# A change to a kernel

A Trainium2 kernel in raw Bass. Each change is traced through the code before it is run; then its result is given, and at the end why.

## The inputs

From the reference program:

~~~python
kernel_name = 'mk_seq_postln_d2_jaxref_r8_ff1b58'
~~~

The reference program's inputs, by name, type and shape:

~~~text
L0_attn_x: float32 [2, 512, 512]
L0_attn_wq: float32 [512, 4096]
L0_attn_wk: float32 [512, 1024]
L0_attn_wv: float32 [512, 1024]
L0_attn_wo: float32 [4096, 512]
L0_ffn_w1: float32 [1792, 512]
L0_ffn_mean_w1: float32 [1792, 512]
L0_ffn_w2: float32 [512, 1792]
L0_ffn_mean_w2: float32 [512, 1792]
L0_ffn_w3: float32 [1792, 512]
L0_ffn_mean_w3: float32 [1792, 512]
L1_attn_Wq: float32 [512, 512]
L1_attn_Wk: float32 [128, 512]
L1_attn_Wv: float32 [128, 512]
L1_attn_Wo: float32 [512, 512]
L1_ffn_Wg: float32 [1376, 512]
L1_ffn_Wu: float32 [1376, 512]
L1_ffn_Wd: float32 [512, 1376]
L1_ffn_ag: float32 [1376]
L1_ffn_au: float32 [1376]
L1_ffn_ad: float32 [512]
~~~

## The kernel

This version passes the check below. Parts that the changes do not touch are left out, as marked.

~~~python
import math
from contextlib import ExitStack
import numpy as np
import concourse.bass as bass
from concourse import mybir
F32 = mybir.dt.float32
F32R = mybir.dt.float32r
ALU = mybir.AluOpType
ACT = mybir.ActivationFunctionType
AX = mybir.AxisListType
P = 128
D = 512
DC = D // P
BATCH, SEQ = 2, 512
TOK = BATCH * SEQ
TT = TOK // P
QT = SEQ // P
KVH0, G0, HD0 = 8, 4, 128
SCALE0 = float(HD0) ** -0.5
WQ0, WK0, WV0, WO0 = 0, 2048, 2560, 3072
WCOLS = 5120
KVH1, G1, HD1 = 8, 4, 16
SCALE1 = 0.25
# ... lines 24 to 30 stand in the diff
INT0, INT1 = 1792, 1376
NT0 = INT0 // P
NT1 = -(-INT1 // P)
# ... lines 34 to 36 left out
DROPPED = -1.6e38
TAKEN = -3.0e38
EPS = 1e-5
SPLIT_PASSES = ((0, 0), (0, 1), (1, 0))
def build_kernel(nc, x, attn0_w, ffn0_w, mean_w, attn1_w, ffn1_w, ad_rows, quant, consts, rope0, rope1, out):
    ctx = ExitStack()
    with ctx:
        def sem(name):
            return ctx.enter_context(nc.semaphore(name))
        with nc.sbuf_tensor("XT", [P, 8192], F32R) as XT:
            pass
        XT1 = ctx.enter_context(nc.sbuf_tensor("XT1", [P, 4096], F32R))
        SG = ctx.enter_context(nc.sbuf_tensor("SG", [P, 8192], mybir.dt.bfloat16))
        AF = ctx.enter_context(nc.sbuf_tensor("AF", [P, 19300], F32))
        with nc.sbuf_tensor("AR", [P, 25600], F32R) as AR:
            pass
        AR1 = ctx.enter_context(nc.sbuf_tensor("AR1", [P, 10240], F32R))
        BF = ctx.enter_context(nc.sbuf_tensor("BF", [P, 15360], F32))
        PS = ctx.enter_context(nc.psum_tensor("PS", [P, 8, 512], F32))
        scr = nc.dram_tensor("rope_scratch", (BATCH, 5, 2, P, SEQ), F32, kind="Internal").ap()
        def f32(view):
            return view.bitcast(F32)
        y = AF[:, 0:4096].rearrange("p (t d) -> p t d", t=TT)
        ident = AF[:, 4096:4224]
# ... lines 61 to 73 left out
        base = 4608
# ... lines 75 to 106 left out
        hT = AR[:, 6144:10240].rearrange("p (r s k) -> p r s k", r=2, s=2)
        W1 = {"q": AR1[:, 0:4096].rearrange("p (s h c k) -> p s h c k", s=2, h=4, c=DC),
              "k": AR1[:, 4096:5120].rearrange("p (s c k) -> p s c k", s=2, c=DC),
# ... lines 110 to 116 stand in the diff
        S1 = [AF[:, base:base + 8192].rearrange("p (h k) -> p h k", h=16),
# ... lines 118 to 149 stand in the diff
        s_x = sem("s_x")
        s_out = sem("s_out")
        def wait(eng, s, v):
            if isinstance(v, int) and v <= 0:
                return
            eng.wait_ge(s, v)
        def mm3(dst, lhs, rhs, n, flags=True, more=False, first=True):
# ... lines 157 to 166 left out
        def turn_pe(pe, k):
            for t in range(TT):
                pe.wait_ge(T["fed"], TT * k + t + 1)
                wait(pe, T["low"], TT * k + t - 1 if t >= 2 else TT * k)
# ... lines 171 to 173 left out
            pe.wait_ge(T["low"], TT * (k + 1))
        def turn_act(act, k):
            for t in range(TT):
                act.wait_ge(T["turned"], TT * k + t + 1)
                nc.scalar.activation(xT[:, 0, :, t * P:(t + 1) * P],
                                     PS[:, t % 2, :].rearrange("p (c k) -> p c k", c=DC),
                                     ACT.Copy).then_inc(T["high"], 1)
        def turn_dve(dve, k, t):
            dve.wait_ge(T["high"], TT * k + t + 1)
            nc.vector.tensor_tensor(xT[:, 1, :, t * P:(t + 1) * P],
                                    PS[:, t % 2, :].rearrange("p (c k) -> p c k", c=DC),
                                    f32(xT[:, 0, :, t * P:(t + 1) * P]), ALU.subtract).then_inc(T["low"], 1)
        def norm_stats(dve, k, place, t, sem_added, n_added):
            dve.wait_ge(sem_added, n_added)
            nc.vector.bn_stats(stats[:, t, :], y[:, t, :]).then_inc(N["stats"], 1)
            dve.wait_ge(N["stats"], TT * (k - 1) + place + 1)
            nc.vector.bn_aggr(mv[:, t, :], stats[:, t, :]).then_inc(N["aggr"], 1)
        def norm_dve(dve, k, turns=True, meanwhile=lambda: None):
            a, v = TT * (k - 1), 6 * (k - 1)
            dve.wait_ge(N["aggr"], a + TT)
            nc.vector.tensor_scalar(var, mv[:, :, 1], EPS, None, ALU.add).then_inc(N["var"], 1)
# ... lines 195 to 202 left out
            nc.vector.tensor_scalar(nwt, nwt, -0.5, 1.5, ALU.mult, ALU.add).then_inc(N["var"], 1)
# ... lines 204 to 206 left out
            for t in range(TT):
                nc.vector.tensor_scalar(y[:, t, :], y[:, t, :], mv[:, t, 0:1], rstd[:, t:t + 1],
                                        ALU.subtract, ALU.mult).then_inc(T["fed"], 1)
# ... lines 210 to 226 left out
        def w_piece(kind, h, layer1=False):
            if layer1:
                src, dst = w_piece(kind, h)
# ... lines 230 to 237 left out
        def split_hi(act, A, kind, g, h=0):
            src, dst = w_piece(kind, h, A is not A0)
# ... lines 240 to 250 left out
        def split_lo(pool, A, kind, g, h=0):
            src, dst = w_piece(kind, h, A is not A0)
# ... lines 253 to 256 left out
        def upcoming(g, u, last_group):
            b, j = u // QT, (u + 1) % QT
            step = 1 if j > 0 else 2
# ... lines 260 to 311 left out
        def pe_attn0(pe):
            def body(g, first, last_group):
                for u in range(NU):
# ... lines 315 to 320 left out
                    for h in range(G0):
                        dst = PS[:, h // 2, (h % 2) * 256 + lo * P:(h % 2) * 256 + 256]
# ... lines 323 to 378 left out
        def act_attn0(act):
# ... lines 380 to 397 left out
            def mean_abs(g, s):
                act.wait_ge(A0["mean_d"], 6 * g + s + 1)
                wait(act, A0["mean_sum"], 6 * (g - 1) + s + 1 + 1)
                nc.scalar.activation(mch[:, s % 2, 0, :], mch[:, s % 2, 0, :], ACT.Abs,
                                     accum_out=part[:, s:s + 1]).then_inc(A0["mean_abs"], 1)
# ... lines 403 to 417 left out
            def body(g, first, last_group):
                for u in range(NU):
# ... lines 420 to 431 left out
                    for h in range(G0):
                        sl = Sm[:, u % 2, h, k0 * P:256]
                        last = nc.scalar.activation(sl, sl, ACT.Exp, bias=negmax[:, h:h + 1], scale=SCALE0,
                                                    accum_out=rsum[:, h:h + 1])
# ... lines 436 to 455 left out
        def pool_attn0(pool):
# ... lines 457 to 459 left out
            def pnorm(n, i):
# ... lines 461 to 506 left out
        def dve_attn0(dve):
# ... lines 508 to 548 left out
            def body(g, first, last_group):
                for u in range(NU):
# ... lines 551 to 560 left out
                    src = PS[:, 0:2, :].rearrange("p a (h k) -> p (a h) k", h=2)[:, :, k0 * P:256]
# ... lines 562 to 699 left out
        def ffn_sign(act, F, j, s):
            act.wait_ge(F["d"], j + 1)
            nc.scalar.activation(raww[:, s, 0], raww[:, s, 0], ACT.Sign).then_inc(F["sign"], 1)
        def ffn_w13_hi(act, F, j, s):
            act.wait_ge(F["w"], j + 1)
            wait(act, F["gate"], 2 * (j - 1))
            nc.scalar.activation(W13[:, s, 0].rearrange("p m c k -> p (m c k)"), raww[:, s, 0, 0:1024],
                                 ACT.Copy).then_inc(F["w13_hi"], 1)
# ... lines 708 to 714 left out
        def act_ffn(act, F, nt, diff):
# ... lines 716 to 720 left out
            def w2_hi(j, s):
                wait(act, F["down"], TT * (j - 1))
                nc.scalar.activation(W2[:, s, 0], raww[:, s, 0, 1024:1536], ACT.Copy).then_inc(F["w2_hi"], 1)
            def silu(j, b, tile_scale):
                act.wait_ge(F["gate"], 2 * j + b + 1)
                wait(act, F["h"], 2 * (j - 1) + b + 1)
                nc.scalar.activation(sg[:, b], PS[:, 2 * b, :], ACT.Silu, scale=tile_scale).then_inc(F["silu"], 1)
            def h_hi(j, s, b):
                act.wait_ge(F["h"], 2 * j + b + 1)
                wait(act, F["down"], TT * (j - 1))
                nc.scalar.activation(hT[:, s, 0, b * SEQ:(b + 1) * SEQ], hh[:, b], ACT.Copy).then_inc(F["h_hi"], 1)
# ... lines 732 to 746 left out
        def dve_ffn(dve, F, nt, diff, k):
# ... lines 748 to 759 left out
            def yadd(j, t):
                dve.wait_ge(F["down"], TT * j + t + 1)
                nc.vector.tensor_tensor(y[:, t, :], PS[:, 4 + t % 4, :], y[:, t, :], ALU.add).then_inc(F["yadd"], 1)
# ... lines 763 to 777 left out
        def pe_ffn(pe, F, nt):
# ... lines 779 to 792 left out
            def body(j, s, first):
                gate(j, s, 0)
                gate(j, s, 1)
                if not first:
                    down(j - 1, 1 - s)
# ... lines 798 to 805 stand in the diff
        NB = 2 * TT
        TILES1 = [0, 1, 2, 3, 5, 6, 7, 4]
        def tile_of(x):
            n = x // 2
            i = TILES1[n] % QT if x < NB else 0
            return n, i, x % 2, (i + 1) * P
        def before(x):
# ... lines 813 to 818 stand in the diff
            assert NT0 % 2 == 0 and WO0 == 2 * FCOLS
            sp.wait_ge(F0["w2_lo"], NT0 - 1)
            sp.dma_start(raw[:, 0:WO0], attn1_w[:, 0:WO0]).then_inc(A1["raw_qkv"], 16)
            sp.wait_ge(F0["yadd"], TT * NT0)
# ... lines 823 to 829 stand in the diff
                sp.wait_ge(R1["lo"], r + 1)
                for s in range(2):
                    sp.dma_start(scr[b, j, s], f32(rq[:, r % 2, s, :])).then_inc(A1[f"stored{r % 2}"], 16)
# ... lines 833 to 853 stand in the diff
                b, j = r // 5, r % 5
                if j < 4:
# ... lines 856 to 864 left out
                    continue
                pe.wait_ge(A1["wv_lo"], 1)
# ... lines 867 to 885 stand in the diff
                for kb in range(i + 1):
                    tn = tcount(x, q, kb)
                    wait(pe, A1["pt"], tn - 1)
                    for h in range(G1):
# ... lines 890 to 895 left out
            def product(x, q, kb):
                n, i, hf, W = tile_of(x)
                tn = tcount(x, q, kb)
                kv = 4 * hf + q
                pe.wait_ge(A1["pt"], tn + 1)
                if kv == 0 and kb == 0:
                    pe.wait_ge(A1["vz"], n // QT + 1)
# ... lines 903 to 906 left out
            def project(n):
                pe.wait_ge(A1["wo_lo"], 1)
                pe.wait_ge(A1["o_lo"], n + 1)
                wait(pe, A1["yadd"], n)
                mm3(PS[:, 7, :], lambda a, c: OT1[:, a, c, :], lambda m, c: W1["o"][:, m, c, :], G1)\
# ... lines 912 to 917 stand in the diff
                    project((xp - 1) // 2)
                if 0 <= xp < NB and tile_of(xp)[1] > 0:
                    pe.wait_ge(A1["cut"], before(xp) + 1)
                    nc.tensor.matmul(PS[:, 7, 0:1], ones, flag_row, start=True, stop=True)\
# ... lines 922 to 934 left out
        def act_attn1(act):
            split_hi(act, A1, "o", 0)
            def swap(r):
                src = PS[:, 6 + r % 2, :]
# ... lines 939 to 941 left out
                nc.scalar.activation(qs[64:128, r % 2, :], src[0:64, :], ACT.Copy).then_inc(R1["swap"], 1)
            swap(0)
            for r in range(NI):
# ... lines 945 to 948 left out
                nc.scalar.activation(rq[:, r % 2, 0, :], rot, ACT.Copy).then_inc(R1["hi"], 1)
                t = r - 2
                if t < 0:
                    continue
# ... lines 953 to 977 stand in the diff
                n, i, hf, W = tile_of(x)
                act.wait_ge(A1["nmax"], x + 1)
                un = 4 * x + q
                if un >= 2:
                    xx, qq = (x, q - 2) if q >= 2 else (x - 1, q + 2)
                    act.wait_ge(A1["turned"], tcount(xx, qq, tile_of(xx)[1]) + 1)
                for h in range(G1):
                    hd = 4 * q + h
                    kw = {} if i > 0 else {"accum_out": rsum1[:, hd:hd + 1]}
# ... lines 987 to 1010 stand in the diff
                    n = (x - 3) // 2
                    act.wait_ge(A1["pv"], tcount(x - 1, 0, 0))
# ... lines 1013 to 1036 stand in the diff
            for k in ("k", "v", "o"):
                split_lo(pool, A1, k, 0)
            pool.wait_ge(A1["tables"], 16)
# ... lines 1040 to 1042 left out
            def norm(x, q):
                n, i, hf, W = tile_of(x)
                pool.wait_ge(A1["rinv"], 4 * x + q + 1)
# ... lines 1046 to 1068 stand in the diff
            dve.wait_ge(A1["tables"], 16)
            def cos(r):
                dve.wait_ge(R1["swap"], r + 1)
# ... lines 1072 to 1074 left out
            for r in range(NI):
# ... lines 1076 to 1079 left out
                v.tensor_tensor(rot, tcos, qs[:, r % 2, :], ALU.add).then_inc(R1["rot"], 1)
                if r + 1 < NI:
                    cos(r + 1)
                dve.wait_ge(R1["hi"], r + 1)
                v.tensor_tensor(rq[:, r % 2, 1, :], rot, f32(rq[:, r % 2, 0, :]), ALU.subtract)\
# ... lines 1085 to 1095 stand in the diff
                dve.wait_ge(A1["tiny"], tiny[0])
            def evac(x, q):
                n, i, hf, W = tile_of(x)
                if x >= 2:
                    dve.wait_ge(A1["exp"], 4 * (x - 2) + q + 1)
# ... lines 1101 to 1116 stand in the diff
                    return
                N = stat_keys(i)
                dve.wait_ge(A1["stat"], 16 * before(x) + 16)
                me, mo, ve, vo = (stat6[:, :, k] for k in (1, 4, 2, 5))
                step(v.tensor_tensor(st["msum"], me, mo, ALU.add))
# ... lines 1122 to 1130 left out
                step(v.tensor_scalar(st["step"], st["spread"], ztab[:, i - 1:i], None, ALU.mult))
                step(v.tensor_scalar(st["nslope"], st["spread"], ztab[:, 2 + i:3 + i], None, ALU.mult))
                v.scalar_tensor_tensor(st["nthr"][:, x % 2], st["msum"], -0.5, st["step"], ALU.mult, ALU.add)\
                    .then_inc(A1["thr"], 1)
            def update(x, r):
# ... lines 1136 to 1142 stand in the diff
                    step(v.tensor_tensor(st["drop"], before_a, a, ALU.subtract))
                    step(v.tensor_tensor(st["scaled"], st["step"], st["drop"], ALU.mult))
                    step(v.scalar_tensor_tensor(st["scaled"], st["nslope"], PRIOR, st["scaled"], ALU.mult, ALU.add))
                    step(v.tensor_tensor(st["square"], st["drop"], st["drop"], ALU.mult))
                    step(v.tensor_scalar(st["square"], st["square"], PRIOR, None, ALU.add))
                    step(v.reciprocal(st["square"], st["square"]))
                    step(v.tensor_tensor(st["scaled"], st["scaled"], st["square"], ALU.mult))
                    step(v.tensor_scalar(st["err"], a, aim, None, ALU.subtract))
                    step(v.tensor_tensor(st["step"], st["scaled"], st["err"], ALU.mult))
# ... lines 1152 to 1193 stand in the diff
                step(v.tensor_copy(flag_int, PS[0:1, 7, 0:1]))
                good = dve.value_load(flag_int)
# ... lines 1196 to 1202 stand in the diff
                            v.max(best[:, h, 0:8], wk)
                            dve.drain()
                            v.match_replace(wk, best[:, h, 0:8], wk, TAKEN)
# ... lines 1206 to 1212 left out
                v.tensor_copy(flag_row, flag_row).then_inc(A1["tau"], 1)
            def final(x, q):
                n, i, hf, W = tile_of(x)
                dve.wait_ge(A1["exp"], 4 * x + q + 1)
                if i > 0:
                    for h in range(4 * q, 4 * q + 4):
                        pr = P1[:, q % 2, h % 4, 0:W]
                        last = v.scalar_tensor_tensor(pr, S1[x % 2][:, h, 0:W], st["tau"][:, x % 2, h:h + 1], pr,
                                                      ALU.is_ge, ALU.mult, accum_out=rsum1[:, h:h + 1])
                    last.then_inc(A1["final"], 1)
                    dve.wait_ge(A1["final"], 4 * before(x) + q + 1)
                v.reciprocal(rinv1[:, 4 * q:4 * q + 4], rsum1[:, 4 * q:4 * q + 4]).then_inc(A1["rinv"], 1)
            for x in range(-1, NB + 2):
                xp = x - 1
# ... lines 1227 to 1250 stand in the diff
                        dve.wait_ge(A1["pv"], tcount(xp, 0, 0))
                    dve.wait_ge(A1["tiny"], 1)
                    dst = Vz.rearrange("p j (v c) -> p j v c", c=P + HD1)[:, :, :, 0:HD1]
                    src = Vc[:, b * QT:(b + 1) * QT, :].rearrange("p j (v c) -> p j v c", c=HD1)
                    v.tensor_copy(dst, src).then_inc(A1["vz"], 1)
                if topk:
                    resolve(xp)
                elif 0 <= xp < NB:
                    v.memset(st["tau"][:, xp % 2], 0.0).then_inc(A1["tau"], 1)
                for q in range(4):
                    if 0 <= xp < NB:
# ... lines 1262 to 1267 stand in the diff
        block = ctx.enter_context(nc.Block())
        @block.sync
        def _(sp):
            for t in range(TT):
                sp.dma_start(y[:, t, :], x[t * P:(t + 1) * P, :]).then_inc(s_x, 16)
            sp.dma_start(ident, consts[:, 0:128]).then_inc(s_const, 16)
            sp.dma_start(mask0, consts[:, 128:384]).then_inc(s_const, 16)
            sp.dma_start(AF[:, base + WCOLS:base + WCOLS + 1024], rope0).then_inc(s_const, 16)
            sp_attn0(sp)
            def free0(sp, slot):
                assert 2 * FCOLS <= WCOLS
                if slot == 0:
                    for k, count in (("q", G0), ("k", 1), ("v", 1), ("o", 1)):
                        sp.wait_ge(A0[f"w{k}_lo"], count * KVH0)
# ... lines 1282 to 1354 left out
def _constants():
    i = np.arange(P)
    ident = np.eye(P, dtype=np.float32)
# ... lines 1358 to 1365 stand in the diff
        return np.concatenate([np.cos(ang), np.sin(ang) * sign], axis=1).astype(np.float32)
    half0 = HD0 // 2
    f0 = (np.float32(10000.0) ** (-np.arange(half0, dtype=np.float32) / np.float32(half0))).astype(np.float32)
    f1 = (np.float32(1.0) / np.float32(10000.0) ** (np.arange(0, HD1, 2, dtype=np.float32) / np.float32(HD1)))
# ... lines 1370 to 1377 left out
    return 0.5 * (lo + hi)
def _quantiles():
# ... lines 1380 to 1387 stand in the diff
def _layout(i):
    wq, wk, wv = (_chunks(np.asarray(i[k])) for k in ("L0_attn_wq", "L0_attn_wk", "L0_attn_wv"))
    wo = np.asarray(i["L0_attn_wo"]).reshape(KVH0, G0, P, D).transpose(0, 2, 1, 3).reshape(KVH0, P, G0 * D)
# ... lines 1391 to 1397 left out
        return np.concatenate([g, u, w2.T.reshape(nt, P, D)], axis=2)
# ... lines 1399 to 1415 left out
    rows = np.broadcast_to(a("L1_ffn_ad")[None, :], (P, D))
    consts, rope0, rope1 = _constants()
# ... lines 1418 to 1432 left out
~~~

## The check

Each version is built for the chip and then run in the instruction-level simulator with its race detector on. The run must end, and the outputs must be finite and agree with the reference within bounds. A version can fail by a data race, a semaphore race, a deadlock, NaN or inf, wrong values, a read of memory that it has not written, or a refusal by the build. The simulator fills memory that was never written with NaN and refuses most reads of bytes that still belong to an earlier tile.

## Change 1, to the kernel above

~~~diff
--- before.py
+++ after.py
@@ -24,7 +24,10 @@
 TOPK = 128
 RESOLVED = P * 16
 WINDOW = 15
-AIM = TOPK - (WINDOW + 1) // 2
+SIDE = (WINDOW + 1) // 2
+AIM = TOPK
+BIG = 2.0 ** 126
+NONE = 99.0
 ROUNDS = 4
 PRIOR = 8.0
 ACC_OF = (0, 1, 0, 2)
@@ -110,7 +113,9 @@
               "v": AR1[:, 5120:6144].rearrange("p (s c k) -> p s c k", s=2, c=DC),
               "o": AR1[:, 6144:10240].rearrange("p (s h k) -> p s h k", s=2, h=4)}
         qst = XT1.rearrange("p (r h k) -> p r h k", r=2, h=16)
-        sgn = SG.rearrange("p (h k) -> p h k", h=16)
+        above = SG[:, 0:1536].rearrange("p (r k) -> p r k", r=3)
+        causal_big = SG[:, 1536:2048]
+        ident_b, big_b, negbig_b = SG[:, 2048:2176], SG[:, 2176:2304], SG[:, 2304:2432]
         kst = AR1[:, 0:4096].rearrange("p (h k) -> p h k", h=KVH1)
         OT1 = AR1[:, 4096:5120].rearrange("p (s h k) -> p s h k", s=2, h=4)
         ident_r, mask_r = AR1[:, 5120:5248], AR1[:, 5248:5376]
@@ -118,32 +123,34 @@
               BF[:, 0:8192].rearrange("p (h k) -> p h k", h=16)]
         rq = BF[:, 0:2048].bitcast(F32R).rearrange("p (r s k) -> p r s k", r=2, s=2)
         Vz = BF[:, 8192:12800].rearrange("p (j k) -> p j k", j=QT)
-        X1 = BF[:, 12800:13824].rearrange("p (r k) -> p r k", r=2)
+        work = BF[:, 12800:13312]
         o = base + 8192
         P1 = AF[:, o:o + 4096].rearrange("p (r h k) -> p r h k", r=2, h=4)
         PT1 = AF[:, o + 4096:o + 5120].rearrange("p (r k) -> p r k", r=2)
         Vc = AF[:, o + 5120:o + 6144].rearrange("p (t k) -> p t k", t=TT)
         assert o + 6144 <= 19300
-        X_even, X_odd = X1[:, 0], [X1[:, 1], AF[:, o + 5120:o + 5632]]
+        bigs = AF[:, base + WCOLS + 1280:base + WCOLS + 1920]
         small = BF[:, 13824:15360]
         names16 = ("nslope", "step", "drop", "scaled", "square", "err", "spread", "msum", "mdiff", "vsum")
         st = {n: small[:, 16 * k:16 * k + 16] for k, n in enumerate(names16)}
         o = 16 * len(names16)
         acc = small[:, o:o + 48].rearrange("p (r h) -> p r h", r=3)
         o += 48
+        st["thr"] = small[:, o:o + 16]
+        o += 16
         for n in ("nthr", "rmax", "nmax", "tau"):
             st[n] = small[:, o:o + 32].rearrange("p (r h) -> p r h", r=2)
             o += 32
         stat6 = small[:, o:o + 96].rearrange("p (h s) -> p h s", h=16)
         ztab = small[:, o + 96:o + 102]
-        iota16 = small[:, o + 104:o + 120]
-        best = small[:, o + 128:o + 384].rearrange("p (h s) -> p h s", h=16)
-        hit = small[:, o + 384:o + 640].rearrange("p (h s) -> p h s", h=16)[:, :, 0:WINDOW]
-        val = small[:, o + 640:o + 896].rearrange("p (h s) -> p h s", h=16)[:, :, 0:WINDOW]
-        flag_row = small[:, o + 896:o + 897]
-        flag_int = small[0:1, o + 897:o + 898].bitcast(mybir.dt.int32)
-        assert o + 898 <= 1280
-        junk = [AF[:, base + 14336:base + 14592].bitcast(mybir.dt.bfloat16), small[:, 1280:1536].bitcast(mybir.dt.bfloat16)]
+        at_tau, at_gap = small[:, o + 102:o + 118], small[:, o + 118:o + 134]
+        flag_row = small[:, o + 134:o + 135]
+        flag_int = small[0:1, o + 135:o + 136].bitcast(mybir.dt.int32)
+        o += 136
+        best, hit, val, gap = (small[:, o + 256 * k:o + 256 * k + 256].rearrange("p (h s) -> p h s", h=16) for k in range(4))
+        o += 1024
+        assert o <= 1536
+        junk = [AF[:, base + 14336:base + 14592].bitcast(mybir.dt.bfloat16), BF[:, 13312:13568].bitcast(mybir.dt.bfloat16)]
         rsum1, rinv1 = AF[:, 4528:4544], AF[:, 4544:4560]
         s_const = sem("s_const")
         s_ready = sem("s_ready")
@@ -798,8 +805,8 @@
             tiles(pe, nt, body)
             down(nt - 1, (nt - 1) % 2)
         A1 = names("a1", "raw_qkv", "raw_wo", "wq_hi", "wq_lo", "wk_hi", "wk_lo", "wv_hi", "wv_lo", "wo_hi", "wo_lo",
-                   "tables", "vproj", "v", "vz", "stored0", "stored1", "kst", "qst0", "qst1", "mask", "mask_r",
-                   "scores", "evac", "tiny", "stat", "nmax", "thr", "acc", "cut", "below", "below_odd", "pick", "tau",
+                   "tables", "vproj", "v", "vz", "stored0", "stored1", "kst0", "kst1", "qst0", "qst1", "mask", "mask_r",
+                   "ring_full", "ring_free", "kneg", "above", "tiny", "stat", "nmax", "thr", "acc", "cut", "tau",
                    "flag_ps", "exp", "final", "rinv", "pnorm", "turned", "pt", "pv", "o_hi", "o_lo", "yproj", "yadd")
         R1 = names("r1", "proj", "swap", "cos", "sin", "rot", "hi", "lo")
         NI = 5 * BATCH
@@ -813,6 +820,12 @@
             return sum(1 for v in range(x) if tile_of(v)[1] > 0)
         def stat_keys(i):
             return P * min(i, 2)
+        def scored(x, h):
+            return 16 * x + 32 * before(x - 1) + h
+        def listed(x, h, side):
+            return 16 * min(x + 2, NB) + 32 * before(x) + 2 * h + side
+        def keys_read(x):
+            return (listed(x, 15, 1) if tile_of(x)[1] > 0 else scored(x, 15)) + 1
         def tcount(x, q, kb):
             return sum(4 * (tile_of(v)[1] + 1) for v in range(x)) + q * (tile_of(x)[1] + 1) + kb
         def sp_attn1(sp):
@@ -823,7 +836,9 @@
             sp.dma_start(raw[:, WO0:WCOLS], attn1_w[:, WO0:WCOLS]).then_inc(A1["raw_wo"], 16)
             sp.dma_start(AF[:, rope1_at:rope1_at + 1024], rope1).then_inc(A1["tables"], 16)
             sp.dma_start(ztab, quant[:, 0:6]).then_inc(A1["mask"], 16)
-            sp.dma_start(iota16, quant[:, 8:24]).then_inc(A1["mask"], 16)
+            sp.dma_start(at_tau, quant[:, 8:24]).then_inc(A1["mask"], 16)
+            sp.dma_start(at_gap, quant[:, 24:40]).then_inc(A1["mask"], 16)
+            sp.dma_start(bigs, consts[:, 896:1536]).then_inc(A1["mask"], 16)
             sp.dma_start(mask0[:, 0:P], consts[:, 768:896]).then_inc(A1["mask"], 16)
             for r in range(NI):
                 b, j = r // 5, r % 5
@@ -833,21 +848,22 @@
             sp.wait_ge(A1["v"], TT)
             for s in range(2):
                 sp.wait_ge(A1[f"stored{s}"], 16 * NI)
-            for n in range(TT):
-                b, i = n // QT, tile_of(2 * n)[1]
+            for x in range(NB):
+                n, i, hf, W = tile_of(x)
+                b = n // QT
+                if x >= 2:
+                    sp.wait_ge(A1["ring_full"], keys_read(x - 2))
                 if n % QT == 0:
-                    if b > 0:
-                        sp.wait_ge(A1["scores"], QT * 32)
-                    for a, s in enumerate((0, 1, 0)):
-                        src = scr[b, 4, s].rearrange("(c h) t -> c h t", c=HD1)
-                        sp.dma_start(f32(kst[a * HD1:(a + 1) * HD1]), src).then_inc(A1["kst"], 16)
-                for x in (2 * n, 2 * n + 1):
-                    if x >= 2:
-                        sp.wait_ge(A1["scores"], 16 * (x - 1))
+                    for low in (0, 64):
+                        for a, s in enumerate((0, 1, 0)):
+                            src = scr[b, 4, s].rearrange("(c h) t -> c h t", c=HD1)
+                            sp.dma_start(f32(kst[low + a * HD1:low + (a + 1) * HD1, 4 * hf:4 * hf + 4]),
+                                         src[:, 4 * hf:4 * hf + 4]).then_inc(A1[f"kst{hf}"], 16)
+                for low in (0, 64):
                     for j in range(2):
                         for a, s in enumerate((0, 0, 1)):
-                            src = scr[b, 2 * (x % 2) + j, s].rearrange("(c h) t -> c h t", c=HD1)
-                            sp.dma_start(f32(qst[a * HD1:(a + 1) * HD1, x % 2, 8 * j:8 * j + 8]),
+                            src = scr[b, 2 * hf + j, s].rearrange("(c h) t -> c h t", c=HD1)
+                            sp.dma_start(f32(qst[low + a * HD1:low + (a + 1) * HD1, x % 2, 8 * j:8 * j + 8]),
                                          src[:, :, i * P:(i + 1) * P]).then_inc(A1[f"qst{x % 2}"], 16)
         def pe_attn1(pe):
             for r in range(NI):
@@ -867,19 +883,35 @@
                 wait(pe, A1["v"], t - 1)
                 mm3(PS[:, 4 + t % 2, 0:P], lambda a, c: xT[:, a, c, t * P:(t + 1) * P],
                     lambda m, c: W1["v"][:, m, c, :], DC).then_inc(A1["vproj"], 1)
-            pe.wait_ge(A1["mask_r"], 2)
+            pe.wait_ge(A1["mask_r"], 6)
+            def slot(k):
+                wait(pe, A1["ring_free"], k - 3)
+                return PS[:, k % 4]
             def scores(x, q):
                 n, i, hf, W = tile_of(x)
                 if q == 0:
-                    pe.wait_ge(A1["kst"], 48 * (n // QT + 1))
-                    pe.wait_ge(A1[f"qst{x % 2}"], 16 * 6 * (x // 2 + 1))
-                for h in range(G1):
-                    head = hf * 16 + 4 * q + h
-                    wait(pe, A1["evac"], 16 * x + 4 * q + h - 3)
-                    nc.tensor.matmul(PS[:, h, 0:W], qst[0:48, x % 2, 4 * q + h, :], kst[0:48, head // G1, 0:W],
+                    pe.wait_ge(A1[f"kst{hf}"], 96 * (n // QT + 1))
+                    pe.wait_ge(A1[f"qst{x % 2}"], 16 * 12 * (x // 2 + 1))
+                for h in range(4 * q, 4 * q + 4):
+                    dst = slot(scored(x, h))
+                    nc.tensor.matmul(dst[:, 0:W], qst[0:48, x % 2, h, :], kst[0:48, 4 * hf + h // G1, 0:W],
                                      start=True, stop=False)
-                    nc.tensor.matmul(PS[:, h, W - P:W], ident_r, mask_r, start=False, stop=True)\
-                        .then_inc(A1["scores"], 1)
+                    nc.tensor.matmul(dst[:, W - P:W], ident_r, mask_r, start=False, stop=True)\
+                        .then_inc(A1["ring_full"], 1)
+            def lists(x, h):
+                n, i, hf, W = tile_of(x)
+                q, k = qst[:, x % 2, h, :], kst[:, 4 * hf + h // G1, 0:W]
+                mark = above[:, h % 3, 0:W]
+                pe.wait_ge(A1["above"], 16 * before(x) + h + 1)
+                dst = slot(listed(x, h, 0))
+                nc.tensor.matmul(dst[:, 0:W], ident_b, causal_big[:, SEQ - W:SEQ], start=True, stop=False)
+                nc.tensor.matmul(dst[:, 0:W], negbig_b, mark, start=False, stop=False)
+                nc.tensor.matmul(dst[:, 0:W], q[0:48], k[0:48], start=False, stop=True).then_inc(A1["ring_full"], 1)
+                if h % 8 == 0:
+                    pe.wait_ge(A1["kneg"], 2 * (n // QT) + hf + 1)
+                dst = slot(listed(x, h, 1))
+                nc.tensor.matmul(dst[:, 0:W], big_b, mark, start=True, stop=False)
+                nc.tensor.matmul(dst[:, 0:W], q[64:112], k[64:112], start=False, stop=True).then_inc(A1["ring_full"], 1)
             def values(x, q):
                 n, i, hf, W = tile_of(x)
                 pe.wait_ge(A1["pnorm"], 4 * x + q + 1)
@@ -912,6 +944,9 @@
                     .then_inc(A1["yproj"], 1)
             for x in range(-1, NB + 2):
                 xp = x - 1
+                if 0 <= xp < NB and tile_of(xp)[1] > 0:
+                    for h in range(16):
+                        lists(xp, h)
                 if x + 1 < NB:
                     scores(x + 1, 0)
                 if xp >= 1 and (xp - 1) % 2:
@@ -953,25 +988,20 @@
                 act.wait_ge(A1["vproj"], t + 1)
                 nc.scalar.activation(Vc[:, t, :], PS[:, 4 + t % 2, 0:P], ACT.Copy).then_inc(A1["v"], 1)
             act.wait_ge(A1["vproj"], TT)
-            act.wait_ge(A1["mask"], 48)
+            act.wait_ge(A1["mask"], 80)
             nc.scalar.activation(ident_r, ident, ACT.Copy).then_inc(A1["mask_r"], 1)
             nc.scalar.activation(mask_r, mask0[:, 0:P], ACT.Copy).then_inc(A1["mask_r"], 1)
-            def count(x, r, heads=range(16)):
+            nc.scalar.activation(ident_b, ident, ACT.Copy).then_inc(A1["mask_r"], 1)
+            nc.scalar.activation(causal_big, bigs[:, 0:SEQ], ACT.Copy).then_inc(A1["mask_r"], 1)
+            nc.scalar.activation(big_b, bigs[:, SEQ:SEQ + P], ACT.Copy).then_inc(A1["mask_r"], 1)
+            nc.scalar.activation(negbig_b, bigs[:, SEQ:SEQ + P], ACT.Copy, scale=-1.0).then_inc(A1["mask_r"], 1)
+            def count(x, r):
                 n, i, hf, W = tile_of(x)
                 act.wait_ge(A1["thr"], ROUNDS * before(x) + r + 1)
-                first = 16 * (ROUNDS * before(x) + r)
-                for h in heads:
-                    if r < ROUNDS - 1:
-                        wait(act, A1["acc"], first + h - 1)
-                        place = junk[h % 2]
-                    else:
-                        k = 8 * (before(x) - 1) + h // 2
-                        if h % 2 == 0:
-                            wait(act, A1["below"], k + 1)
-                        else:
-                            wait(act, A1["below_odd"], 2 * k + 1)
-                        place = sgn[:, h, :]
-                    nc.scalar.activation(place[:, 0:W], S1[x % 2][:, h, 0:W], ACT.Sign,
+                first = 16 * ((ROUNDS - 1) * before(x) + r)
+                for h in range(16):
+                    wait(act, A1["acc"], first + h - 1)
+                    nc.scalar.activation(junk[h % 2][:, 0:W], S1[x % 2][:, h, 0:W], ACT.Sign,
                                          bias=st["nthr"][:, x % 2, h:h + 1],
                                          accum_out=acc[:, ACC_OF[r], h:h + 1]).then_inc(A1["acc"], 1)
             def exp(x, q):
@@ -987,24 +1017,15 @@
                     last = nc.scalar.activation(P1[:, q % 2, h, 0:W], S1[x % 2][:, hd, 0:W], ACT.Exp,
                                                 bias=st["nmax"][:, x % 2, hd:hd + 1], scale=SCALE1, **kw)
                 last.then_inc(A1["exp"], 1)
-            def pt(x, q, between=lambda: None):
+            def pt(x, q):
                 for kb in range(tile_of(x)[1] + 1):
-                    if kb > 0:
-                        between()
                     tn = tcount(x, q, kb)
                     act.wait_ge(A1["turned"], tn + 1)
                     wait(act, A1["pv"], tn - 1)
                     nc.scalar.activation(PT1[:, tn % 2, :], PS[:, 4 + tn % 2, :], ACT.Copy).then_inc(A1["pt"], 1)
             for x in range(0, NB + 2):
                 xp = x - 1
-                search = x < NB and tile_of(x)[1] > 0
-                counted = 0
-                def last_round(heads=1):
-                    nonlocal counted
-                    if search:
-                        upto = min(counted + heads, 16)
-                        count(x, ROUNDS - 1, range(counted, upto))
-                        counted = upto
+                search, shown = x < NB and tile_of(x)[1] > 0, 0 <= xp < NB
                 if search:
                     count(x, 0)
                 if x >= 3 and x % 2:
@@ -1013,24 +1034,22 @@
                     wait(act, A1["yproj"], n)
                     nc.scalar.activation(OT1[:, 0], PS[:, 6, :].rearrange("p (h k) -> p h k", h=4), ACT.Copy)\
                         .then_inc(A1["o_hi"], 1)
+                if shown:
+                    exp(xp, 0)
                 if search:
-                    for r in range(1, ROUNDS - 1):
-                        count(x, r)
-                if 0 <= xp < NB:
-                    exp(xp, 0)
+                    count(x, 1)
+                if shown:
                     exp(xp, 1)
-                    last_round(6)
+                if search:
+                    count(x, 2)
+                if shown:
                     act.wait_ge(A1["tau"], xp + 1)
-                    pt(xp, 0, last_round)
+                    pt(xp, 0)
                     exp(xp, 2)
-                    last_round()
-                    pt(xp, 1, last_round)
+                    pt(xp, 1)
                     exp(xp, 3)
-                    last_round()
-                    pt(xp, 2, last_round)
-                    last_round(2)
-                    pt(xp, 3, last_round)
-                last_round(16)
+                    pt(xp, 2)
+                    pt(xp, 3)
         def pool_attn1(pool):
             for h in range(4):
                 split_lo(pool, A1, "q", 0, h)
@@ -1046,23 +1065,17 @@
                 sl = P1[:, q % 2, :, 0:W]
                 nc.gpsimd.tensor_tensor(sl, sl, rinv1[:, 4 * q:4 * q + 4].unsqueeze(2).to_broadcast([P, G1, W]),
                                         ALU.mult).then_inc(A1["pnorm"], 1)
-            def below(x, pair):
-                n, i, hf, W = tile_of(x)
-                h, k = 2 * pair + 1, 8 * before(x) + pair
-                dst = X_odd[pair % 2][:, 0:W]
-                pool.wait_ge(A1["vz"], 1)
-                wait(pool, A1["pick"], 6 * (k - 1))
-                pool.wait_ge(A1["acc"], 16 * (ROUNDS * before(x) + ROUNDS - 1) + h + 1)
-                nc.gpsimd.tensor_scalar(dst, sgn[:, h, 0:W], 0.0, DROPPED, ALU.max, ALU.mult)\
-                    .then_inc(A1["below_odd"], 1)
-                pool.wait_ge(A1["below_odd"], 2 * k + 1)
-                nc.gpsimd.tensor_tensor(dst, dst, S1[x % 2][:, h, 0:W], ALU.add).then_inc(A1["below_odd"], 1)
+            def negate(b, hf):
+                k = kst[64:112, 4 * hf:4 * hf + 4]
+                pool.wait_ge(A1[f"kst{hf}"], 96 * (b + 1))
+                nc.gpsimd.tensor_scalar(k, f32(k), -1.0, None, ALU.mult).then_inc(A1["kneg"], 1)
+            negate(0, 0)
+            negate(0, 1)
             for x in range(NB):
-                if tile_of(x)[1] > 0:
-                    for pair in range(8):
-                        below(x, pair)
                 for q in range(4):
                     norm(x, q)
+                if x in (2 * QT - 2, 2 * QT - 1):
+                    negate(1, x % 2)
         def dve_attn1(dve):
             v = nc.vector
             nc.vector.memset(Vz, 0.0).then_inc(A1["tiny"], 1)
@@ -1085,11 +1098,12 @@
                     .then_inc(R1["lo"], 1)
             dve.wait_ge(A1["v"], TT)
             dve.wait_ge(A1["wo_lo"], 1)
-            dve.wait_ge(A1["mask"], 48)
-            dve.wait_ge(A1["mask_r"], 2)
+            dve.wait_ge(A1["mask"], 80)
+            dve.wait_ge(A1["mask_r"], 6)
             for s in range(2):
                 dve.wait_ge(A1[f"stored{s}"], 16 * NI)
-            tiny = [1]
+            v.memset(gap, 1.0).then_inc(A1["tiny"], 1)
+            tiny = [2]
             def step(ins):
                 ins.then_inc(A1["tiny"], 1)
                 tiny[0] += 1
@@ -1101,16 +1115,17 @@
                     if tile_of(x - 2)[1] > 0:
                         dve.wait_ge(A1["final"], 4 * before(x - 2) + q + 1)
                 for h in range(4 * q, 4 * q + 4):
-                    dve.wait_ge(A1["scores"], 16 * x + h + 1)
-                    v.tensor_scalar(S1[x % 2][:, h, 0:W], PS[:, h % 4, 0:W], 0.0, TAKEN, ALU.add, ALU.max,
-                                    accum_out=st["rmax"][:, x % 2, h:h + 1]).then_inc(A1["evac"], 1)
+                    k = scored(x, h)
+                    dve.wait_ge(A1["ring_full"], k + 1)
+                    v.tensor_scalar(S1[x % 2][:, h, 0:W], PS[:, k % 4, 0:W], 0.0, TAKEN, ALU.add, ALU.max,
+                                    accum_out=st["rmax"][:, x % 2, h:h + 1]).then_inc(A1["ring_free"], 1)
                 if i > 0:
                     for h in range(4 * q, 4 * q + 4):
-                        dve.wait_ge(A1["evac"], 16 * x + h + 1)
+                        dve.wait_ge(A1["ring_free"], scored(x, h) + 1)
                         v.bn_stats(stat6[:, h, :], S1[x % 2][:, h, 0:stat_keys(i)]).then_inc(A1["stat"], 1)
             def start(x):
                 n, i, hf, W = tile_of(x)
-                dve.wait_ge(A1["evac"], 16 * x + 16)
+                dve.wait_ge(A1["ring_free"], scored(x, 15) + 1)
                 v.tensor_scalar(st["nmax"][:, x % 2], st["rmax"][:, x % 2], -SCALE1, None, ALU.mult)\
                     .then_inc(A1["nmax"], 1)
                 if i == 0:
@@ -1136,7 +1151,7 @@
                 n, i, hf, W = tile_of(x)
                 aim = 2.0 * AIM - W
                 a, before_a, t = acc[:, ACC_OF[r]], acc[:, ACC_OF[r - 1]], st["nthr"][:, x % 2]
-                dve.wait_ge(A1["acc"], 16 * (ROUNDS * before(x) + r + 1))
+                dve.wait_ge(A1["acc"], 16 * ((ROUNDS - 1) * before(x) + r + 1))
                 if r < 2:
                     step(v.scalar_tensor_tensor(st["step"], a, aim, st["nslope"], ALU.subtract, ALU.mult))
                 else:
@@ -1152,42 +1167,38 @@
                     step(v.tensor_tensor(st["err"], st["err"], st["err"], ALU.mult))
                     step(v.scalar_tensor_tensor(st["step"], st["err"], (WINDOW - 1.0) ** 2 + 1, st["step"],
                                                 ALU.is_gt, ALU.mult))
-                v.tensor_tensor(t, t, st["step"], ALU.add).then_inc(A1["thr"], 1)
-            def pick(x, pair):
+                if r < 2:
+                    v.tensor_tensor(t, t, st["step"], ALU.add).then_inc(A1["thr"], 1)
+                else:
+                    v.scalar_tensor_tensor(st["thr"], t, -1.0, st["step"], ALU.mult, ALU.subtract).then_inc(A1["thr"], 1)
+            def mark(x, h):
                 n, i, hf, W = tile_of(x)
-                even, odd = X_even[:, 0:W], X_odd[pair % 2][:, 0:W]
-                h, k = 2 * pair, 8 * before(x) + pair
-                wait(dve, A1["pick"], 6 * k - 1)
-                dve.wait_ge(A1["acc"], 16 * (ROUNDS * before(x) + ROUNDS - 1) + h + 1)
-                v.scalar_tensor_tensor(even, sgn[:, h, 0:W], DROPPED, S1[x % 2][:, h, 0:W],
-                                       ALU.mult, ALU.min).then_inc(A1["below"], 1)
-                dve.wait_ge(A1["below"], k + 1)
-                v.max(best[:, h, 0:8], even).then_inc(A1["pick"], 1)
-                dve.wait_ge(A1["below_odd"], 2 * k + 2)
-                v.max(best[:, h + 1, 0:8], odd).then_inc(A1["pick"], 1)
-                dve.wait_ge(A1["pick"], 6 * k + 1)
-                v.match_replace(even, best[:, h, 0:8], even, TAKEN).then_inc(A1["pick"], 1)
-                dve.wait_ge(A1["pick"], 6 * k + 2)
-                v.match_replace(odd, best[:, h + 1, 0:8], odd, TAKEN).then_inc(A1["pick"], 1)
-                dve.wait_ge(A1["pick"], 6 * k + 3)
-                v.max(best[:, h, 8:16], even).then_inc(A1["pick"], 1)
-                dve.wait_ge(A1["pick"], 6 * k + 4)
-                v.max(best[:, h + 1, 8:16], odd).then_inc(A1["pick"], 1)
+                if h == 0:
+                    dve.wait_ge(A1["thr"], ROUNDS * (before(x) + 1))
+                v.tensor_scalar(above[:, h % 3, 0:W], S1[x % 2][:, h, 0:W], st["thr"][:, h:h + 1], -1.0,
+                                ALU.is_ge, ALU.add, accum_out=acc[:, 2, h:h + 1]).then_inc(A1["above"], 1)
+            def pick(x, h):
+                W = tile_of(x)[3]
+                for side in range(2):
+                    k = listed(x, h, side)
+                    dve.wait_ge(A1["ring_full"], k + 1)
+                    v.max(best[:, h, SIDE * side:SIDE * side + SIDE], PS[:, k % 4, 0:W]).then_inc(A1["ring_free"], 1)
             def cut(x):
                 n, i, hf, W = tile_of(x)
-                missing, after = rsum1, rsum1
-                wait(dve, A1["pnorm"], 4 * x)
-                dve.wait_ge(A1["acc"], 16 * ROUNDS * (before(x) + 1))
-                step(v.tensor_scalar(missing, acc[:, ACC_OF[3]], -0.5, TOPK - W / 2.0, ALU.mult, ALU.add))
-                step(v.tensor_tensor(hit, iota16.unsqueeze(1).to_broadcast([P, 16, 16])[:, :, 0:WINDOW],
-                                     missing.unsqueeze(2).to_broadcast([P, 16, 16])[:, :, 0:WINDOW], ALU.is_equal))
-                dve.wait_ge(A1["pick"], 6 * (8 * before(x) + 8))
-                step(v.tensor_tensor(val, hit, best[:, :, 0:WINDOW], ALU.mult))
-                step(v.tensor_reduce(st["tau"][:, x % 2], val, AX.X, ALU.add))
-                step(v.tensor_tensor(val, hit, best[:, :, 1:WINDOW + 1], ALU.mult))
-                step(v.tensor_reduce(after, val, AX.X, ALU.add))
-                step(v.tensor_tensor(after, after, st["tau"][:, x % 2], ALU.is_lt))
-                v.tensor_reduce(flag_row, after, AX.X, ALU.add).then_inc(A1["cut"], 1)
+                missing, below, over = st["square"], st["err"], st["scaled"]
+                rows = missing.unsqueeze(2).to_broadcast([P, 16, 16])
+                dve.wait_ge(A1["above"], 16 * (before(x) + 1))
+                step(v.tensor_scalar(missing, acc[:, 2], -1.0, float(TOPK - W), ALU.mult, ALU.add))
+                step(v.tensor_tensor(hit, at_tau.unsqueeze(1).to_broadcast([P, 16, 16]), rows, ALU.is_equal))
+                dve.wait_ge(A1["ring_free"], listed(x, 15, 1) + 1)
+                step(v.tensor_tensor(val, hit, best, ALU.mult))
+                step(v.tensor_reduce(below, val[:, :, 0:SIDE], AX.X, ALU.add))
+                step(v.tensor_reduce(over, val[:, :, SIDE:2 * SIDE], AX.X, ALU.add))
+                step(v.tensor_tensor(st["tau"][:, x % 2], below, over, ALU.subtract))
+                step(v.tensor_tensor(gap[:, :, 0:WINDOW], best[:, :, 0:WINDOW], best[:, :, 1:WINDOW + 1], ALU.is_gt))
+                step(v.tensor_tensor(hit, at_gap.unsqueeze(1).to_broadcast([P, 16, 16]), rows, ALU.is_equal))
+                step(v.tensor_tensor(val, hit, gap, ALU.mult))
+                v.tensor_reduce(flag_row, val.rearrange("p h s -> p (h s)"), AX.X, ALU.add).then_inc(A1["cut"], 1)
             def resolve(x):
                 n, i, hf, W = tile_of(x)
                 dve.wait_ge(A1["flag_ps"], before(x) + 1)
@@ -1196,7 +1207,7 @@
                 with dve.If(good != RESOLVED):
                     dve.wait_ge(A1["exp"], 4 * x + 2)
                     for h in range(16):
-                        row, wk = S1[x % 2][:, h, 0:W], X_even[:, 0:W]
+                        row, wk = S1[x % 2][:, h, 0:W], work[:, 0:W]
                         v.tensor_copy(wk, row)
                         dve.drain()
                         with dve.Fori(0, TOPK // 8):
@@ -1227,24 +1238,27 @@
                 topk = 0 <= xp < NB and tile_of(xp)[1] > 0
                 done = (x - 3) // 2 if x >= 3 and x % 2 else -1
                 search = 0 <= x < NB and tile_of(x)[1] > 0
-                for pair in range(8):
+                if topk:
+                    mark(xp, 0)
+                    mark(xp, 1)
+                for h in range(16):
                     if topk:
-                        pick(xp, pair)
-                    if search and pair in (2, 5):
-                        update(x, (pair - 2) // 3)
-                    if done >= 0 and pair == 3:
+                        if h + 2 < 16:
+                            mark(xp, h + 2)
+                        pick(xp, h)
+                    if search and h in (6, 14):
+                        update(x, (h - 6) // 8)
+                    if done >= 0 and h == 7:
                         dve.wait_ge(A1["o_hi"], done + 1)
                         v.tensor_tensor(OT1[:, 1], PS[:, 6, :].rearrange("p (h k) -> p h k", h=4), f32(OT1[:, 0]),
                                         ALU.subtract).then_inc(A1["o_lo"], 1)
-                    if done >= 0 and pair == 7:
+                    if done >= 0 and h == 15:
                         dve.wait_ge(A1["yproj"], done + 1)
                         t = TILES1[done]
                         v.tensor_tensor(y[:, t, :], PS[:, 7, :], y[:, t, :], ALU.add).then_inc(A1["yadd"], 1)
                         norm_stats(dve, 3, done, t, A1["yadd"], done + 1)
                 if topk:
                     cut(xp)
-                if search:
-                    update(x, 2)
                 if 0 <= xp < NB and xp % (2 * QT) == 0:
                     b = xp // (2 * QT)
                     if b > 0:
@@ -1262,6 +1276,8 @@
                         final(xp, q)
                     if x + 1 < NB:
                         evac(x + 1, q)
+                    if search and q == 2:
+                        update(x, 2)
                 if x + 1 < NB:
                     start(x + 1)
         CONST_DMAS = 3
@@ -1358,8 +1374,10 @@
     neg = np.float32(NEG)
     prev = np.where(i[None, :] > i[:, None], np.float32(0), neg)
     diag = np.where(i[None, :] <= i[:, None], np.float32(0), neg)
+    causal = np.concatenate([np.zeros((P, 384), np.float32), diag], axis=1)
     consts = np.concatenate([ident, prev, diag, np.zeros((P, 384), np.float32),
-                             np.maximum(diag, np.float32(DROPPED))], axis=1).astype(np.float32)
+                             np.maximum(diag, np.float32(DROPPED)),
+                             np.where(causal < 0, -2 * BIG, -BIG), BIG * ident], axis=1).astype(np.float32)
     def table(inv_freq, freq_of_row):
         ang = np.arange(SEQ, dtype=np.float32)[None, :] * inv_freq[freq_of_row][:, None]
         sign = np.where(np.arange(P) < 64, np.float32(-1), np.float32(1))[:, None]
@@ -1380,8 +1398,11 @@
     q = np.arange(P)[:, None] + P * np.arange(1, QT)[None, :] + 1.0
     z = np.vectorize(_normal_quantile)(1.0 - AIM / q)
     slope = 0.25 * np.sqrt(2 * np.pi) * np.exp(z * z / 2) / q
-    one_to_16 = np.broadcast_to(np.arange(1.0, 17.0), (P, 16))
-    return np.concatenate([-0.5 * z, -slope, np.zeros((P, 2)), one_to_16], axis=1).astype(np.float32)
+    j = np.arange(SIDE)
+    at_tau = np.concatenate([np.where(j < SIDE - 1, j + 1, NONE), -j])
+    at_gap = np.concatenate([np.where(j < SIDE - 1, j + 1, NONE), np.where(j < SIDE - 1, -1 - j, 0)])
+    where = np.broadcast_to(np.concatenate([at_tau, at_gap]), (P, 4 * SIDE))
+    return np.concatenate([-0.5 * z, -slope, np.zeros((P, 2)), where], axis=1).astype(np.float32)
 def _chunks(w):
     n = w.shape[1] // P
     return w.reshape(DC, P, n, P).transpose(2, 1, 0, 3)
~~~

### Trace

1. Hunks in order.
- `AIM`=128, `SIDE`=8, `BIG`=2^126.
- `SG`: `above` (3 slots), `causal_big`, `ident_b`, `big_b`, `negbig_b`.
- `work`, `bigs` in `AF`, new `small` layout, `junk[1]` moved.
- Semaphores `kst0/1`, `ring_full`, `ring_free`, `kneg`, `above`.
- Counters `scored`, `listed`, `keys_read`.
- SP: five `mask` DMAs; `kst` and `qst` also loaded at partitions 64:112.
- PE: ring over PSUM banks 0-3; new `lists`.
- ACT: four copies; three count rounds; new order.
- Pool: `below` removed, `negate` added.
- DVE: `gap` memset, `mark`, `pick` from PSUM, new `cut`, `update(x, 2)` moved.
- Host: `consts` and `quant` widened.

2. Layout. `small`: 160+48+16+128=352, +136=488, +1024=1512 ≤ 1536. `work` 12800:13312, `junk[1]` 13312:13568 and `small` from 13824 are disjoint. `consts` has 896+512+128=1536 columns and `quant` 3+3+2+32=40, matching both slices.

3. `bigs` is base+6400..7040, inside `S1[0]`. ACT reads it after `mask` ≥ 80 (five DMAs × 16). DVE waits `mask_r` ≥ 6 before its first `evac` overwrites it. The DMA follows `sp.wait_ge(F0["yadd"], TT * NT0)`. The lines placing `qs`, `rot`, `tcos` and `rope1_at` are left out, so an overlap with them cannot be formed.

4. `SG` takes the space of the released `XT`. The ACT copies follow `act.wait_ge(A1["vproj"], TT)`, the last `xT` reader of this phase. Every `SG` view is written under that name before PE reads it: four by ACT (`mask_r` ≥ 6), `above` by `mark`.

5. Does the ring numbering match issue order? Tiles x=0,1,14,15 have i=0. PE trip x issues `lists(x-1)`, then `scores(x+1)`. Scores 0..3 take 0..63. Trip 3: `listed(2,0,0)`=16·4=64, running to 95; `scored(4,0)`=64+32·before(3)=96. Last list: `listed(13,0,0)`=240+32·11=592..623; `scored(15,0)`=240+32·12=624. DVE frees in the same order, picks of xp and then `evac(x+1)`. `slot(k)` waits `ring_free` ≥ k−3, meaning entry k−4 on the same bank has been read. Only PE increments `ring_full` and only DVE `ring_free`.

6. Can `mark` overwrite a slot of `above` that PE still reads? The order is mark0, mark1, mark2, pick0, mark3. mark3 reuses slot 0, and pick0 has waited `ring_full` ≥ `listed(x,0,1)`+1. That increment sits on the last matmul of `lists(x,0)`. The Trainium skill, "TensorE: Matmul & The Clock Gate", states that matmuls complete in program order, so both reads of slot 0 are done. PE in turn waits `above` ≥ 16·before+h+1.

7. `kst` and `qst` reloads. Each half gets 2×3 DMAs = 96 and each x gets 2×2×3 = 12 DMAs = 192; the waits take full totals. Reloading `qst[x%2]` waits `keys_read(x-2)`, the final list matmul of x−2 (where x−2 has i=0, its last score matmul). At x=8, heads 0:4 of `kst` were last read by `lists(6)`, covered by `keys_read(6)`; x=9 pairs with `lists(7)`. The waits on 96 by PE and Pool precede the second batch of increments, through `ring_full` and through `kneg` (`lists(2)` waits 1, `lists(3)` waits 2).

8. `negate` waits 96·(b+1) and works in place in SBUF on the same partitions. `kneg` reaches 3 after `norm(6,·)` and 4 after `norm(7,·)`. `lists(8)` needs 2·1+0+1=3 and `lists(9)` needs 4. `kst0` reaches 192 once `lists(6)` ends, early in trip 7, so Pool is not held.

9. Is there a cycle at h==15, where DVE waits `yproj`? PE issues `project` after `lists(xp)` and `scores(x+1,0)`. With lists at L..L+31, the last of those scores is L+35 and needs `ring_free` ≥ L+32. `pick(xp,15)` supplies exactly that before the wait. At x=3 both sides name tile 0. `o_lo` comes at h==7 from `o_hi`, which waits for the previous trip's `pv` and, from x=5 on, the previous `yproj`.

10. ACT against DVE. `thr` gets one increment from `start` and three from `update`, 4 per tile. `count(x,r)` waits 4·before+r+1 and `mark` waits 4·(before+1). `acc` gets 48 per tile and `update` waits 16·(3·before+r+1). `count(x,1)` needs the update at h=6 and `count(x,2)` the one at h=14. `exp(xp,0)` and `exp(xp,1)` wait only on the previous trip's `turned`. `update(x,2)` follows `final(xp,2)`, whose `exp(xp,2)` comes after `count(x,2)` on ACT. No wait points forward.

11. Removed waits.
- `pnorm` in `cut`: `final(xp,q)` rewrites `rinv1`, read by `norm(xp-1,q)`. `exp(xp,0)` waits `turned` of (xp−1, 2), which follows `pnorm` of that quarter; q=1 uses (xp−1, 3). Both cover the read.
- `vz` on Pool guarded only the alias of `X_odd` on `Vc`, which is gone.

12. DVE scratch. `update(x,2)` rewrites `st["thr"]` after `cut` waited `above` ≥ 16·(before+1). `square`, `err` and `scaled` are each read by a `step` in `cut` that completes before later use. ACT writes only `acc[:,0]` and `acc[:,1]`, leaving `acc[:,2]` to `mark`. `tiny = [2]` counts both memsets. All 16 columns of `best` are written per head, and `gap[:,:,15]` keeps its 1.0.

13. Values. If the added −1.0 also applied to the output, `mark` would be 0 above the threshold and −1 below, summing to count−W. Then `missing` = 128−count.
- List 0: −BIG+BIG=0 first, then the score; above and masked keys stay near −BIG.
- List 1: −score for keys above.
- −2^127 is finite in bf16 and fp32, so `hit·best` gives no NaN.
- m in 1..7: tau=`best[m-1]`, gap index m−1.
- m=0: tau=−`best[8]`, gap index 15.
- m=−1: tau=−`best[9]`, gap index 8.
- m=−2 to −7 go on in the same way; m outside −7..7 gives no hit, the flag misses `RESOLVED` and the exact fallback runs; m=99 needs a count of 29 after three rounds.
If −1.0 only seeded the sum, `missing` would be 129−W−count, far negative, and the fallback would run every time.

14. Operand legality. `v.max` takes one PSUM input and writes SBUF. Side 1 writes one bank from a 128-row matmul and then from rows 64:112. The Trainium skill, "PSUM — Partial Sum Buffer", warns of two writes from different row tiles of one tiling mode into one bank. Here `big_b` occupies all rows, including 64:112. The row-0 and row-64 products of `lists` go to different banks, with a full-row matmul between them. Both operands start at partition 64, as the tile position requires. Each group opens with `start=True` over the full width W. On mixing bf16 and float32r matmuls in one group the Trainium skill does not say.

15. Weighing. No printed line gives a certain fault: counts agree, no cycle forms and the selection is exact or falls back. Open risks, in the order they would be met: a build refusal of the row-64 float32r matmul or the bf16 `mark` with a summed accumulator, then an overlap of `bigs` with unprinted buffers. The riskiest new access is the reuse of `above[:, h % 3]`, closed by `dve.wait_ge(A1["ring_full"], k + 1)` in `pick`. The version is expected to pass.

Verdict before the run: it passes the check (chance of passing: 60 in 100).

### Result

The version failed with a data race.

~~~text
RaceCondition: Serialization hazard (Pool instruction with Q7 core 0 reading SBUF partitions 64-79 then Pool instruction with Q7 core 4 reading SBUF partitions 64-79): the earlier instruction is Pool instruction #392 and engine Pool is only synchronized with Pool instructions through #389 when the current instruction issues; two Q7 cores both reading, or both writing, the same 16 SBUF partitions at the same time can corrupt data and hang the Pool engine (seen on trn2 hardware). Make the Pool engine wait for the earlier instruction's completion before it issues the current one.
Earlier instruction:
I-11099 :  PL TensorScalarPtr wait:S[a1_kst1]>=96 out=[dt.float32r@AR1_set+657408:[[10240, 48], [1, 2048]]] in=[dt.float32@AR1_set+657408:[[10240, 48], [1, 2048]], -1] op0=AluOpType.mult reverse0=False op1=AluOpType.bypass reverse1=False apply_transpose=False is_tensor_scalar_addr=False is_scalar_tensor_tensor=False is_tensor_tensor_scan=False negate_second_output=False  update:S[a1_kneg]++1
Current instruction:
I-11101 :  PL TensorTensor wait:S[a1_rinv]>=1 out=[dt.float32@AF_set+12800:[[19300, 128], [512, 4], [1, 128]]] in=[dt.float32@AF_set+12800:[[19300, 128], [512, 4], [1, 128]], dt.float32@AF_set+4544:[[19300, 128], [1, 4], [0, 128]]] op=AluOpType.mult  update:S[a1_pnorm]++1
~~~

## Trying a fix

The earlier line, #392, is `negate(0, 1)`: it waits `a1_kst1` ≥ 96 and updates `a1_kneg`. Its operand `kst[64:112, ...]` starts at partition 64, so Q7 cores 0, 1 and 2 serve partitions 64-79, 80-95 and 96-111. The current line is the first `norm`, waiting `a1_rinv` ≥ 1, over 128 partitions, where cores 4, 5 and 6 serve those groups. Pool is synchronized only through #389, since no Pool wait counts `kneg`. The added `negate` set this off. A repair can await `negate`'s completion before the next Pool instruction; placed inside `negate`, the wait serves all four calls. The mirrored slip is in the loop: `norm(x, 3)` may still run when `negate(1, x % 2)` issues, and the `kst` wait does not count it. There `pnorm` ≥ 4·x+4 is needed.

~~~diff
--- before.py
+++ after.py
@@ -1070,4 +1070,5 @@
                 pool.wait_ge(A1[f"kst{hf}"], 96 * (b + 1))
                 nc.gpsimd.tensor_scalar(k, f32(k), -1.0, None, ALU.mult).then_inc(A1["kneg"], 1)
+                pool.wait_ge(A1["kneg"], 2 * b + hf + 1)
             negate(0, 0)
             negate(0, 1)
@@ -1076,4 +1077,5 @@
                     norm(x, q)
                 if x in (2 * QT - 2, 2 * QT - 1):
+                    pool.wait_ge(A1["pnorm"], 4 * x + 4)
                     negate(1, x % 2)
         def dve_attn1(dve):
~~~

The calls raise `kneg` to 1, 2, 3 and 4, exactly what 2·b+hf+1 asks, and `pnorm` stands at 28 and 32 after `norm(6, 3)` and `norm(7, 3)`. Each new wait counts only Pool increments already issued, so no cycle arises. No space changes. The run stopped before the first `lists`, so its mixed bf16 and float32r groups, the row-64 matmul and the new selection values may hide a second fault; that is the main risk. Chance of passing: 66 in 100.

The patched version passed the check.

The run confirms that the two completion waits satisfy the check, and `lists` now passes too; the patched version was not run on a chip. This is a cure: Pool waits for real completions. Only the wait after `negate(0, 0)` is more than this hazard needs, since `negate(0, 1)` uses the same cores; a single wait for 2 after both calls would do there. The `pnorm` hunk was not tested alone. Pool gives up overlap between `negate` and its neighbours.

## Why change 1 failed

The deciding rule comes from the message: two Q7 cores must not both read, or both write, one group of 16 SBUF partitions at once, even where the bytes differ, as `AR1` and `AF` do here. Before the change, `norm` and `below` both spanned all 128 partitions, so each core kept its own group. The message reports corruption and hangs on trn2.

The trace in hindsight. Step 8 stopped short at a sentence that is true in itself: "`negate` waits 96·(b+1) and works in place in SBUF on the same partitions." It checked the waits against SP and PE, but never set `negate` beside its Pool neighbours. Step 15's "No printed line gives a certain fault" proved false for that reason, and the access it called riskiest, the reuse of `above[:, h % 3]`, was not the one reported.

The printed code showed the signs: two start partitions on one engine, and only `pool.wait_ge(A1["rinv"], 4 * x + q + 1)` printed between `negate(0, 1)` and the operation of `norm(0, 0)`. The warning of the Trainium skill, "GPSIMD Engine Reference", that consecutive Pool instructions are no barrier between Q7 cores was the cue.

Step 10 is also wrong that `exp(xp, 0)` and `exp(xp, 1)` wait only on `turned`: `act.wait_ge(A1["nmax"], x + 1)` is printed too. DVE raises that count in `start` of an earlier trip, so no wait points forward and the fault does not turn on it.

The counts in steps 2, 3, 5, 7 and 10 recount correctly. The lines that step 15 ranked as risks (row-64 matmul, bf16 `mark`, `bigs`) stand unchanged in the patched version, which builds and passes the simulator, so none of those risks came true there; none is run on a chip.

To carry over. When a change adds a Pool instruction whose partition range starts elsewhere than its neighbours' (64 here against 0) and overlaps them, check for a completion wait on Pool both after it and before it, even when the two touch different buffers.
